# A change to a kernel

A Trainium2 kernel in Tile for eight cores. Each change is traced through the code before it is run; then its result is given, and at the end why.

## The inputs

From the reference program:

~~~python
kernel_name = 'mk_seq_preln_d1_jaxref_r8_6ce528'
_drawn_inputs = setup_float32
def setup_float32(seed: int=0):
    np.random.seed(seed)
    _w = jnp.asarray
    def _L0_attn_setup():
        import jax, jax.numpy as jnp
        import numpy as np
        key = jax.random.key(0)
        ks = jax.random.split(key, 5)
        B, S, D = (1, 512, 256)
        H, Dh = (16, 128)
        scale = 1.0 / np.sqrt(D).astype(np.float32)
        return {'x': jax.random.normal(ks[0], (B, S, D), dtype=jnp.float32), 'W_K': jax.random.normal(ks[1], (H, Dh, D), dtype=jnp.float32) * scale, 'W_Q': jax.random.normal(ks[2], (H, Dh, D), dtype=jnp.float32) * scale, 'W_V': jax.random.normal(ks[3], (H, Dh, D), dtype=jnp.float32) * scale, 'W_O': jax.random.normal(ks[4], (D, H * Dh), dtype=jnp.float32) * scale}
    _L0_attn_in = _L0_attn_setup()
    def _L0_ffn_setup():
        import jax, jax.numpy as jnp
        import numpy as np
        EPS = 1e-08
        def _quantize(w):
            gamma = jnp.mean(jnp.abs(w))
            return jnp.clip(jnp.round(w / (gamma + EPS)), -1.0, 1.0)
        def _bitlinear(x, w):
            return jnp.matmul(x, _quantize(w).T)
        key = jax.random.key(0)
        k1, k2, k3, k4 = jax.random.split(key, 4)
        d, h = (256, 704)
        x = jax.random.normal(k1, (4, 256, d), dtype=jnp.float32)
        w1 = jax.random.normal(k2, (h, d), dtype=jnp.float32)
        w2 = jax.random.normal(k3, (h, d), dtype=jnp.float32)
        w3 = jax.random.normal(k4, (d, h), dtype=jnp.float32)
        return {'x': x, 'w1': w1, 'w2': w2, 'w3': w3}
    _L0_ffn_in = _L0_ffn_setup()
    _d = {'L0_attn_x': _L0_attn_in['x'], 'L0_attn_W_K': _L0_attn_in['W_K'], 'L0_attn_W_Q': _L0_attn_in['W_Q'], 'L0_attn_W_V': _L0_attn_in['W_V'], 'L0_attn_W_O': _L0_attn_in['W_O'], 'L0_ffn_w1': _L0_ffn_in['w1'], 'L0_ffn_w2': _L0_ffn_in['w2'], 'L0_ffn_w3': _L0_ffn_in['w3']}
    _x0 = _d['L0_attn_x']
    _d['L0_attn_x'] = jax.random.normal(jax.random.fold_in(jax.random.key(0), 1), (4, 1024, 256), dtype=_x0.dtype)
    del _x0
    return _d
def setup_float32(seed=0):
    import zlib
    import numpy as np
    out = dict(_drawn_inputs(seed))
    spreads = {}
    factors = {}
    for name, (base, spread) in spreads.items():
        noise = np.random.default_rng([zlib.crc32(name.encode()), seed]).standard_normal(out[name].shape)
        drawn = base * np.exp(spread * noise) if base else spread * noise
        out[name] = jnp.asarray(drawn.astype(out[name].dtype))
    for name, factor in factors.items():
        out[name] = (out[name] * factor).astype(out[name].dtype)
    return out
def setup_inputs():
    return {k: jnp.asarray(v).astype(jnp.bfloat16) for k, v in setup_float32(0).items()}
~~~

## The kernel

This version passes the check below. Lines that stand in the diff are not repeated here, as marked.

~~~python
from concourse import mybir
import concourse.bass as bass
from concourse.libnrt import (
    PhysicalAddress,
    get_dma_mask_from_physical,
    logical_to_physical_core_id,
)
BF = mybir.dt.bfloat16
F32 = mybir.dt.float32
ACTF = mybir.ActivationFunctionType
OP = mybir.AluOpType
AX = mybir.AxisListType
POOL = mybir.EngineType.Pool
GROUP = [list(range(8))]
def input_shard_spec():
    return {
        "L0_attn_x": (("core_a", "core_b"), None, None),
        "L0_attn_W_K": ("hbm", None, None),
        "L0_attn_W_Q": ("hbm", None, None),
        "L0_attn_W_V": ("hbm", None, None),
        "L0_attn_W_O": (None, "hbm"),
    }
def route(arm, rank):
    logical = arm.logical - arm.logical % 8 + rank
    phys = logical_to_physical_core_id(logical, arm.node_id_4, trn_type="TRN2")
    pa = PhysicalAddress.from_phys(phys, node_id=arm.node_id_4)
    return pa.pnc, pa.rid, get_dma_mask_from_physical(arm.pa.phys, phys)
def bits(mask, n=16):
    out = 0
    for e in range(16):
        if mask >> e & 1 and n:
            out |= 1 << e
            n -= 1
# ... lines 34 to 39 stand in the diff
    w1, w2, w3 = (ins["L0_ffn_" + k] for k in ("w1", "w2", "w3"))
    out = outs[0]
    H = 8
    HID = 704
    KO = [0, 128, 256, 384, 512, 576]
    PE = mybir.EngineType.PE
    DVE = mybir.EngineType.DVE
    ACT = mybir.EngineType.Activation
    SC = 1.0 / float(128.0) ** 0.5
# ... lines 49 to 56 stand in the diff
        xs = cp.tile([128, 8, 256], BF, name="xs")
        xv = x[0].rearrange("(t p) d -> p t d", p=128)
        for i in range(4):
            eng = nc.sync if i % 2 == 0 else nc.scalar
            eng.dma_start(out=xs[:, 2 * i : 2 * i + 2, :], in_=xv[:, 2 * i : 2 * i + 2, :])
        wqT = cp.tile([128, 2, H * 128], BF, name="wqT")
        wkT = cp.tile([128, 2, H * 128], BF, name="wkT")
        wvT = cp.tile([128, 2, H * 128], BF, name="wvT")
        woT = cp.tile([128, H, 256], BF, name="woT")
        w1T = cp.tile([128, 2, HID], BF, name="w1T")
        w2T = cp.tile([128, 2, HID], BF, name="w2T")
        w3T = cp.tile([128, 6, 256], BF, name="w3T")
        for src, dst in ((wq, wqT), (wk, wkT), (wv, wvT)):
            nc.sync.dma_start(out=dst[:], in_=src.rearrange("h p d -> (h p) d"), transpose=True)
        nc.sync.dma_start(out=w1T[:], in_=w1[:, :], transpose=True)
        nc.sync.dma_start(out=w2T[:], in_=w2[:, :], transpose=True)
        nc.sync.dma_start(out=w3T[:, 0:5, :], in_=w3[:, 0:640], transpose=True)
        nc.sync.dma_start(out=w3T[:, 5, :], in_=w3[:, 576:704], transpose=True)
        nc.sync.dma_start(out=woT[:], in_=wo[:, :], transpose=True)
        par_s = nc.sync.partition_id() % 2
        par_pe = nc.tensor.partition_id() % 2
        xo = cp.tile([128, 4, 256], BF, name="xo")
        xmv = x[0].rearrange("(c h p) d -> h p c d", h=2, p=128)
        nc.sync.dma_start(
            out=xo[:], in_=xmv[bass.ds(1 - par_s, 1), :, :, :].rearrange("o p c d -> (o p) c d")
        )
        ident = cp.tile([128, 128], BF, name="ident")
        nc.gpsimd.memset(ident[:], 1.0)
        nc.gpsimd.affine_select(
# ... lines 86 to 96 stand in the diff
        qk = cp.tile([128, H, 2, 1024], BF, name="qk")
        V = cp.tile([128, 8, H, 130], BF, name="V")
        nc.gpsimd.memset(V[:, :, :, 128:130], 1.0)
# ... lines 100 to 106 stand in the diff
            p = ps_z.tile([128, 512], F32, name="heat", tag="z")
            for _ in range(n):
                nc.tensor.matmul(p[:], warm[:, 0:128], warm[:], start=True, stop=True)
        def stats(src, dst):
            st = wp.tile([128, 6], F32, name="st", tag="st", bufs=8)
            nc.vector.bn_stats(st[:], src)
            nc.vector.bn_aggr(dst, st[:])
        def normalize(dst, src, mv, rs):
            nc.vector.tensor_scalar(
# ... lines 116 to 130 stand in the diff
        def ln_apply(i):
            t = 2 * i
            normalize(xh[:, t, :], xs[:, t, :], mv1[:, t, :], rs1[:, t : t + 1])
            t = 2 * i + 1
# ... lines 135 to 213 stand in the diff
                znorm[c, h // 2] = wp.tile([128, 2, 2, 128], BF, name="zn", tag="zn", bufs=3)
            zn = znorm[c, h // 2]
            z = ps_z.tile([128, 2, 130], F32, name="z", tag="z")
            for t in range(2):
                n = 2 * c + t + 1
                for j in range(n):
                    e, off, qs = where[c, h, j]
                    o = off + q0 + t * 128 - qs
                    nc.tensor.matmul(
                        z[:, t, 0:129], e[:, o : o + 128], V[:, j, h, 0:129], start=j == 0, stop=j == n - 1
                    )
            nc.vector.reciprocal(rz[:, c, h, :, :], z[:, :, 128:129])
            nc.vector.tensor_tensor(
# ... lines 227 to 239 stand in the diff
                nc.tensor.matmul(
                    p[:], zTs[c][:, h, bass.ds(off, 128)], woT[:, h, :], start=h == 0, stop=h == H - 1
                )
            return p
        def out_theirs(c):
            p = out_rows(c, (1 - par_pe) * 128)
            nc.vector.tensor_tensor(out=send[:, c, :], in0=p[:], in1=xo[:, c, :], op=OP.add)
        mine = {}
        def out_mine(c):
            p = out_rows(c, par_pe * 128)
            if c < 3:
                mine[c] = cp.tile([128, 256], F32, name=f"mine{c}")
                nc.vector.tensor_copy(mine[c][:], p[:])
            else:
                mine[c] = p
        sums = cp.tile([128, 4], F32, name="sums")
# ... lines 256 to 268 stand in the diff
                nc.vector.tensor_scalar(
# ... lines 270 to 282 stand in the diff
            nc.vector.tensor_tensor(out=x1[:], in0=mine[c][:], in1=recv[:, c, :], op=OP.add)
            xn = wp.tile([128, 256], BF, name="xn", tag="xn")
            mv = wp.tile([128, 2], F32, name="mv", tag="mv")
            rs = wp.tile([128, 1], F32, name="rs", tag="rs")
# ... lines 287 to 293 stand in the diff
            xn = ff[c][1]
            pt = ps_m.tile([128, 2, 128], BF, name="pt2", tag="m")
            for d in range(2):
                nc.tensor.transpose(pt[:, d, :], xn[:, d * 128 : d * 128 + 128], ident[:])
# ... lines 298 to 323 stand in the diff
            for k in range(6):
                lo = 64 if k == 5 else 0
                nc.tensor.matmul(y[:], hid[lo:128, k, :], w3T[lo:128, k, :], start=k == 0, stop=k == 5)
            nc.vector.scalar_tensor_tensor(
                out=gat[:, c, 0, :], in0=y[:], scalar=0.5, in1=x1[:], op0=OP.mult, op1=OP.add
            )
        fine = cp.tile([128, 4 * H * 2], F32, name="fine")
        okc = cp.tile([128, 1], F32, name="okc")
        okall = cp.tile([128, 8, 1], F32, name="okall")
        badi = cp.tile([1, 1], mybir.dt.int32, name="badi")
        def count_fine():
            v = rz[:].rearrange("p c h t o -> p (c h t o)")
            nc.vector.tensor_scalar(out=fine[:], in0=v, scalar1=1e-12, scalar2=None, op0=OP.is_ge)
            nc.vector.scalar_tensor_tensor(
                out=fine[:], in0=v, scalar=1e12, in1=fine[:], op0=OP.is_le, op1=OP.mult
            )
            nc.vector.reduce_sum(out=okc[:], in_=fine[:], axis=AX.X)
        def count_bad():
            tot = ps_m.tile([128, 8], F32, name="okt", tag="m")
            nc.tensor.matmul(tot[:], ones_f[:], okall[:].rearrange("p r o -> p (r o)"), start=True, stop=True)
            got = cp.tile([1, 1], F32, name="got")
            nc.vector.reduce_sum(out=got[:], in_=tot[0:1, :], axis=AX.X)
            nc.vector.tensor_scalar(
                out=badi[:], in0=got[:], scalar1=-1.0, scalar2=8.0 * 128 * 64, op0=OP.mult, op1=OP.add
# ... lines 348 to 361 stand in the diff
            )
# ... lines 363 to 371 stand in the diff
                nc.tensor.transpose(pt[:], e[:, j * 128 : j * 128 + 128], ident[:])
                nc.vector.tensor_copy(eT[:, j * 128 : j * 128 + 128], pt[:])
            for j in range(t + 1):
                nc.tensor.matmul(
                    z[:, 0, 0:129], eT[:, j * 128 : j * 128 + 128], V[:, j, h, 0:129], start=j == 0, stop=j == t
                )
            nc.vector.reciprocal(top[:], z[:, 0, 128:129])
            zn = wp.tile([128, 128], BF, name="zx", tag="zx")
            nc.vector.tensor_scalar(out=zn[:], in0=z[:, 0, 0:128], scalar1=top[:], scalar2=None, op0=OP.mult)
            pt = ps_m.tile([128, 128], BF, name="pe", tag="m")
            nc.tensor.transpose(pt[:], zn[:], ident[:])
            nc.vector.tensor_copy(zTs[t // 2][:, h, t % 2 * 128 : t % 2 * 128 + 128], pt[:])
        ov = out.rearrange("b (c h p) d -> c h p b d", h=2, p=128)
        line = []
        def send_exchange(c, arm):
            pid, rid, mask = route(arm, (arm.logical % 8) ^ 1)
            line[0].remote_dma(
                recv[:, c, :], send[:, c, :], remote_sem=line[1][c],
                pid=pid, routing_id=rid, dma_engine_mask=bits(mask),
            )
            line[0].wait_inc(line[1][c], popcount(bits(mask)), acquire=[recv[:, c, :]])
        def send_gather(c, arm):
            me = arm.logical % 8
            if me:
                pid, rid, mask = route(arm, 0)
                line[0].remote_dma(
                    gat[:, c, me, :], gat[:, c, 0, :], remote_sem=line[2][c],
                    pid=pid, routing_id=rid, dma_engine_mask=bits(mask),
                )
            else:
                n = 0
                for r in range(1, 8):
                    logical = arm.logical - arm.logical % 8
                    src = logical_to_physical_core_id(logical + r, arm.node_id_4, trn_type="TRN2")
                    n += popcount(bits(get_dma_mask_from_physical(src, arm.pa.phys)))
                line[0].wait_inc(line[2][c], n, acquire=[gat[:, c, :, :]])
        def talk(xc, gc):
            for arm in tc.SwitchCoreId([POOL]):
                if xc is not None:
                    send_exchange(xc, arm)
                if gc is not None:
                    send_gather(gc, arm)
# ... lines 414 to 494 stand in the diff
                    okall[:], okc[:], remote_sem=cc.sems[8], repeat="R p f -> S p R f"
                )
                cc.wait_inc(cc.sems[8], 16, acquire=[okall[:]])
                count_bad()
                talk(None, 3)
        bad = nc.values_load(badi[0:1, 0:1], min_val=0, max_val=8 * 128 * 64)
        with tc.If(bad > 0):
            for t in range(8):
                for h in range(H):
                    exact(h, t)
            with tc.collective(replica_groups=GROUP, shared_outs=[recv[:], gat[:]], sems=8) as cc:
                line[:] = cc, cc.sems[0:4], cc.sems[4:8]
                for c in range(4):
                    out_theirs(c)
                    talk(c, None)
# ... lines 510 to 515 stand in the diff
~~~

## The check

Each version is built for the chip and then run in the instruction-level simulator with its race detector on. The run must end, and the outputs must be finite and agree with the reference within bounds. A version can fail by a data race, a semaphore race, a deadlock, NaN or inf, wrong values, a read of memory that it has not written, or a refusal by the build. The simulator fills memory that was never written with NaN and refuses most reads of bytes that still belong to an earlier tile. Tile gives a tile its slot at its first write; tiles of one tag take their slots in the order in which the code first writes them, while other ready work may be reordered; a deadlock over slots is found when the kernel is built.

## Change 1, to the kernel above

~~~diff
--- before.py
+++ after.py
@@ -34,6 +34,55 @@
     return out
 def popcount(mask):
     return bin(mask).count("1")
+class Plan:
+    HOP = 0.18
+    def __init__(self, psum):
+        self.tasks, self.done, self.now = [], {}, 0.0
+        self.free = dict(act=0.0, dve=0.0, pool=0.0)
+        self.held = {k: [0.0] * n for k, n in psum.items()}
+    def add(self, name, fn, pe=0.0, after=(), chain=(), psum=None, bufs=1):
+        self.tasks.append((name, fn, pe, after, chain, psum, bufs))
+    def ready(self, task):
+        name, fn, pe, after, chain, psum, bufs = task
+        if any(a not in self.done for a in after):
+            return None
+        at = max([self.done[a] for a in after], default=0.0)
+        if psum:
+            at = max(at, self.held[psum][bufs - 1])
+        return at
+    def emit(self, task):
+        name, fn, pe, after, chain, psum, bufs = task
+        at = max(self.now, self.ready(task)) if pe else self.ready(task)
+        if pe:
+            self.now = at + pe
+            at = self.now
+        picks, first = [], None
+        for step in chain:
+            ends = {e: max(at + self.HOP, self.free.get(e, 0.0)) + us for e, us in step.items()}
+            e = min(ends, key=ends.get)
+            self.free[e] = at = ends[e]
+            first = at if first is None else first
+            if len(step) > 1:
+                picks.append(e)
+        if psum:
+            self.held[psum] = sorted(self.held[psum][bufs:] + [first + self.HOP] * bufs)
+        self.done[name] = at + self.HOP
+        fn(*picks)
+    def run(self):
+        while self.tasks:
+            best = None
+            for task in self.tasks:
+                at = self.ready(task)
+                if at is None:
+                    continue
+                if at <= self.now:
+                    best = (at, task)
+                    break
+                if best is None or at < best[0] - 1e-9:
+                    best = (at, task)
+            assert best, [t[0] for t in self.tasks]
+            self.tasks.remove(best[1])
+            self.emit(best[1])
 def kernel(tc, ins, outs):
     nc = tc.nc
     x, wk, wq, wv, wo = (ins["L0_attn_" + k] for k in ("x", "W_K", "W_Q", "W_V", "W_O"))
@@ -49,8 +98,8 @@
     with (
         tc.sbuf_pool(name="const", bufs=1) as cp,
         tc.sbuf_pool(name="work", bufs=2) as wp,
-        tc.sbuf_pool(name="probs", bufs=14) as pp,
-        tc.psum_pool(name="ps_s", bufs=2) as ps_s,
+        tc.sbuf_pool(name="probs", bufs=30) as pp,
+        tc.psum_pool(name="ps_s", bufs=4) as ps_s,
         tc.psum_pool(name="ps_z", bufs=2) as ps_z,
         tc.psum_pool(name="ps_m", bufs=2) as ps_m,
     ):
@@ -86,11 +135,15 @@
             out=ident[:], in_=ident[:], pattern=[[-1, 128]], compare_op=OP.is_equal,
             fill=0.0, base=0, channel_multiplier=1,
         )
+        tri = cp.tile([128, 2, 128], BF, name="tri")
+        nc.gpsimd.memset(tri[:], 1.0)
+        nc.gpsimd.affine_select(
+            out=tri[:], in_=tri[:], pattern=[[0, 2], [1, 128]], compare_op=OP.is_ge, fill=0.0, base=0,
+            channel_multiplier=-1,
+        )
         ones_f = cp.tile([128, 128], F32, name="ones_f")
         nc.vector.memset(ones_f[:], 1.0)
-        epsc = cp.tile([128, 1], F32, name="epsc")
-        nc.vector.memset(epsc[:], 1e-5)
-        mhalf = cp.tile([128, 1], F32, name="mhalf")
+        mhalf = cp.tile([128, 4], F32, name="mhalf")
         nc.vector.memset(mhalf[:], -0.5)
         warm = cp.tile([128, 512], BF, name="warm")
         nc.vector.memset(warm[:], 0.5)
@@ -100,7 +153,6 @@
         xT = cp.tile([128, 2, 1024], BF, name="xT")
         xh = cp.tile([128, 8, 256], BF, name="xh")
         gat = cp.tile([128, 4, 8, 256], BF, name="gat")
-        nc.gpsimd.memset(gat[:, :, 1:8, :].bitcast(F32), 0.0)
         recv = cp.tile([128, 4, 256], F32, name="recv")
         send = cp.tile([128, 4, 256], F32, name="send")
         def heat(n):
@@ -116,15 +168,15 @@
                 out=dst, in0=src, scalar1=mv[:, 0:1], scalar2=rs, op0=OP.subtract, op1=OP.mult
             )
         mv1 = cp.tile([128, 8, 2], F32, name="mv1")
-        sd1 = cp.tile([128, 8], F32, name="sd1")
+        ve1 = cp.tile([128, 8], F32, name="ve1")
         rs1 = cp.tile([128, 8], F32, name="rs1")
         nb1 = cp.tile([128, 8], F32, name="nb1")
         def ln_stats(g):
             sl = slice(4 * g, 4 * g + 4)
             for t in range(4 * g, 4 * g + 4):
                 stats(xs[:, t, :], mv1[:, t, :])
-            nc.scalar.activation(sd1[:, sl], mv1[:, sl, 1], ACTF.Sqrt, bias=epsc[:])
-            nc.vector.reciprocal(rs1[:, sl], sd1[:, sl])
+            nc.vector.tensor_scalar(out=ve1[:, sl], in0=mv1[:, sl, 1], scalar1=1e-5, scalar2=None, op0=OP.add)
+            nc.gpsimd.tensor_tensor(out=rs1[:, sl], in0=ve1[:, sl], in1=mhalf[:], op=OP.pow)
             nc.vector.scalar_tensor_tensor(
                 out=nb1[:, sl], in0=mv1[:, sl, 0], scalar=-1.0, in1=rs1[:, sl], op0=OP.mult, op1=OP.mult
             )
@@ -135,79 +187,58 @@
             nc.scalar.activation(
                 xh[:, t, :], xs[:, t, :], ACTF.Identity, scale=rs1[:, t : t + 1], bias=nb1[:, t : t + 1]
             )
-        def ln_transpose(i):
+        def ln_transpose(i, eng="dve"):
             pt = ps_m.tile([128, 2, 2, 128], BF, name="pt", tag="m")
             for t in range(2):
                 for c in range(2):
                     nc.tensor.transpose(pt[:, c, t, :], xh[:, 2 * i + t, c * 128 : c * 128 + 128], ident[:])
-            nc.vector.tensor_copy(
-                xT[:, :, 256 * i : 256 * i + 256].rearrange("p c (t q) -> p c t q", t=2), pt[:]
-            )
-        evac_n = [0]
-        def evac(o, i, share=2):
-            evac_n[0] += 1
-            if evac_n[0] % share:
+            evac(eng, xT[:, :, 256 * i : 256 * i + 256].rearrange("p c (t q) -> p c t q", t=2), pt[:])
+        def evac(eng, o, i):
+            if eng == "act":
+                nc.scalar.copy(o, i)
+            else:
                 nc.vector.tensor_copy(o, i)
-            else:
-                nc.scalar.copy(o, i)
-        def proj_qk_big(h):
-            ts, hs = slice(0, 512), slice(h * 128, h * 128 + 128)
-            p = ps_s.tile([128, 2, 512], F32, name="p", tag="s")
-            for w, wT in enumerate((wqT, wkT)):
-                for c in range(2):
-                    nc.tensor.matmul(p[:, w, :], wT[:, c, hs], xT[:, c, ts], start=c == 0, stop=c == 1)
-            evac(qk[:, h, :, ts], p[:])
-        def proj_v_big(t):
-            p = ps_s.tile([128, 2, 512], F32, name="p", tag="s")
-            for g in range(2):
-                for c in range(2):
-                    nc.tensor.matmul(
-                        p[:, g, :], xT[:, c, t * 128 : t * 128 + 128], wvT[:, c, g * 512 : g * 512 + 512],
-                        start=c == 0, stop=c == 1,
-                    )
-            evac(V[:, t, :, 0:128], p[:].rearrange("p g (h e) -> p (g h) e", h=4))
-        def proj_qk(h, w):
-            ts, hs = slice(512, 1024), slice(h * 128, h * 128 + 128)
-            p = ps_m.tile([128, 512], F32, name="pm", tag="m")
+        def proj_qk(h, w, half, eng):
+            ts, hs = slice(512 * half, 512 * half + 512), slice(h * 128, h * 128 + 128)
+            p = ps_s.tile([128, 512], F32, name="p", tag="s")
             for c in range(2):
                 nc.tensor.matmul(p[:], (wqT, wkT)[w][:, c, hs], xT[:, c, ts], start=c == 0, stop=c == 1)
-            evac(qk[:, h, w, ts], p[:])
-        def proj_v(t, g):
-            p = ps_m.tile([128, 512], F32, name="pm", tag="m")
+            evac(eng, qk[:, h, w, ts], p[:])
+        def proj_v(t, g, eng):
+            p = ps_s.tile([128, 512], F32, name="p", tag="s")
             for c in range(2):
                 nc.tensor.matmul(
                     p[:], xT[:, c, t * 128 : t * 128 + 128], wvT[:, c, g * 512 : g * 512 + 512],
                     start=c == 0, stop=c == 1,
                 )
-            evac(V[:, t, g * 4 : g * 4 + 4, 0:128], p[:].rearrange("p (h e) -> p h e", h=4))
+            evac(eng, V[:, t, g * 4 : g * 4 + 4, 0:128], p[:].rearrange("p (h e) -> p h e", h=4))
         rz = cp.tile([128, 4, H, 2, 1], F32, name="rz")
         zTs = [cp.tile([128, H, 256], BF, name=f"zT{c}") for c in range(4)]
         where = {}
         znorm = {}
-        def scores(c, h):
-            q0 = c * 256
-            pieces = [(j, q0, 256) for j in range(2 * c + 1)] + [(2 * c + 1, q0 + 128, 128)]
-            for g0 in range(0, len(pieces), 4):
-                grp = pieces[g0 : g0 + 4]
-                w = sum(p[2] for p in grp)
-                s = ps_s.tile([128, 1024], F32, name="s", tag="s")
-                e = pp.tile([128, 1024], BF, name="e", tag="e")
-                off = 0
-                for j, qs, n in grp:
-                    nc.tensor.matmul(
-                        s[:, off : off + n], qk[:, h, 1, j * 128 : j * 128 + 128],
-                        qk[:, h, 0, qs : qs + n], start=True, stop=True,
+        def scores(c, h, g, eng=None):
+            q0, j0 = c * 256, 2 * g
+            w = 384 if g == c else 512
+            s = ps_s.tile([128, 512], F32, name="s", tag="s")
+            e = pp.tile([128, 512], BF, name="e", tag="e")
+            for i in range(2):
+                skip = 128 if g == c and i else 0
+                nc.tensor.matmul(
+                    s[:, 256 * i : 256 * i + 256 - skip],
+                    qk[:, h, 1, (j0 + i) * 128 : (j0 + i) * 128 + 128],
+                    qk[:, h, 0, q0 + skip : q0 + 256], start=True, stop=True,
+                )
+                where[c, h, j0 + i] = (e, 256 * i, q0 + skip)
+            nc.scalar.activation(e[:, 0:w], s[:, 0:w], ACTF.Exp, scale=SC)
+            if g == c:
+                d = e[:].rearrange("p (i q) -> p i q", i=2)[:, :, 0:128]
+                if eng == "pool":
+                    nc.gpsimd.affine_select(
+                        out=d, in_=d, pattern=[[0, 2], [1, 128]], compare_op=OP.is_ge, fill=0.0, base=0,
+                        channel_multiplier=-1,
                     )
-                    where[c, h, j] = (e, off, qs)
-                    off += n
-                nc.scalar.activation(e[:, 0:w], s[:, 0:w], ACTF.Exp, scale=SC)
-                for j, qs, n in grp:
-                    if j >= 2 * c:
-                        o = where[c, h, j][1]
-                        nc.gpsimd.affine_select(
-                            out=e[:, o : o + 128], in_=e[:, o : o + 128], pattern=[[1, 128]],
-                            compare_op=OP.is_ge, fill=0.0, base=0, channel_multiplier=-1,
-                        )
+                else:
+                    nc.vector.tensor_tensor(out=d, in0=d, in1=tri[:], op=OP.mult)
         def values(c, h):
             q0 = c * 256
             if h % 2 == 0:
@@ -227,13 +258,13 @@
                 out=zn[:, h % 2, :, :], in0=z[:, :, 0:128], in1=rz[:, c, h, :, :].to_broadcast([128, 2, 128]),
                 op=OP.mult,
             )
-        def flip(c, hp):
+        def flip(c, hp, eng):
             zn = znorm[c, hp]
             pt = ps_m.tile([128, 2, 2, 128], BF, name="pt", tag="m")
             for hh in range(2):
                 for t in range(2):
                     nc.tensor.transpose(pt[:, hh, t, :], zn[:, hh, t, :], ident[:])
-            nc.vector.tensor_copy(zTs[c][:, 2 * hp : 2 * hp + 2, :], pt[:].rearrange("p a t q -> p a (t q)"))
+            evac(eng, zTs[c][:, 2 * hp : 2 * hp + 2, :], pt[:].rearrange("p a t q -> p a (t q)"))
         def out_rows(c, off):
             p = ps_m.tile([128, 256], F32, name="po", tag="m")
             for h in range(H):
@@ -256,13 +287,17 @@
         nc.vector.memset(sums[:], 0.0)
         wviews = [w[:].rearrange("p c n -> p (c n)") for w in (w1T, w2T, w3T)]
         th = cp.tile([128, 2, 3], F32, name="th")
-        def quant_scale():
-            junk = cp.tile([128, 6 * 256], BF, name="junk")
-            for i, v in enumerate((wviews[0], wviews[1], wviews[2][:, 0:1280], wviews[2][64:128, 1280:1536])):
-                p, n = v.shape
-                nc.scalar.activation(junk[128 - p : 128, 0:n], v, ACTF.Abs, accum_out=sums[128 - p : 128, i : i + 1])
+        junk = cp.tile([128, 6 * 256], BF, name="junk")
+        def quant_scale(i, eng):
+            v = (wviews[0], wviews[1], wviews[2][:, 0:1280], wviews[2][64:128, 1280:1536])[i]
+            p, n = v.shape
+            acc = sums[128 - p : 128, i : i + 1]
+            if eng == "act":
+                nc.scalar.activation(junk[128 - p : 128, 0:n], v, ACTF.Abs, accum_out=acc)
+            else:
+                nc.vector.reduce_sum(out=acc, in_=v, axis=AX.X, apply_absolute_value=True)
+        def quant_total():
             nc.vector.tensor_tensor(out=sums[:, 2:3], in0=sums[:, 2:3], in1=sums[:, 3:4], op=OP.add)
-        def quant_total():
             tot = ps_m.tile([128, 3], F32, name="tot", tag="m")
             nc.tensor.matmul(tot[:], ones_f[:], sums[:, 0:3], start=True, stop=True)
             for i, sgn in enumerate((0.5, -0.5)):
@@ -270,13 +305,22 @@
                     out=th[:, i, :], in0=tot[:], scalar1=sgn / (HID * 256.0), scalar2=sgn * 1e-8,
                     op0=OP.mult, op1=OP.add,
                 )
-        def quant(i):
+        low = [cp.tile([128, 6 * 256], BF, name=f"low{i}") for i in range(3)]
+        def quant_low(i):
             v = wviews[i]
-            n = v.shape[1]
-            lo = wp.tile([128, 6 * 256], BF, name="lo", tag="lo", bufs=1)
-            nc.vector.tensor_scalar(out=lo[:, 0:n], in0=v, scalar1=th[:, 1, i : i + 1], scalar2=None, op0=OP.is_lt)
+            nc.vector.tensor_scalar(
+                out=low[i][:, 0 : v.shape[1]], in0=v, scalar1=th[:, 1, i : i + 1], scalar2=None, op0=OP.is_lt
+            )
+        def quant_high(i):
+            v = wviews[i]
             nc.vector.tensor_scalar(out=v, in0=v, scalar1=th[:, 0, i : i + 1], scalar2=None, op0=OP.is_gt)
-            nc.vector.tensor_tensor(out=v, in0=v, in1=lo[:, 0:n], op=OP.subtract)
+        def quant_sub(i, k, eng):
+            v = wviews[i]
+            n = v.shape[1] // 2
+            sl = slice(k * n, k * n + n)
+            (nc.gpsimd if eng == "pool" else nc.vector).tensor_tensor(
+                out=v[:, sl], in0=v[:, sl], in1=low[i][:, sl], op=OP.subtract
+            )
         ff = {}
         def ffn_norm(c):
             x1 = wp.tile([128, 256], F32, name="x1", tag="x1")
@@ -287,7 +331,7 @@
             stats(x1[:], mv[:])
             ve = wp.tile([128, 1], F32, name="ve", tag="ve")
             nc.vector.tensor_scalar(out=ve[:], in0=mv[:, 1:2], scalar1=1e-5, scalar2=None, op0=OP.add)
-            nc.gpsimd.tensor_tensor(out=rs[:], in0=ve[:], in1=mhalf[:], op=OP.pow)
+            nc.gpsimd.tensor_tensor(out=rs[:], in0=ve[:], in1=mhalf[:, 0:1], op=OP.pow)
             normalize(xn[:], x1[:], mv, rs[:])
             ff[c] = [x1, xn]
         def ffn_flip(c):
@@ -298,26 +342,25 @@
             xnT = wp.tile([128, 2, 128], BF, name="xnT", tag="xnT")
             nc.vector.tensor_copy(xnT[:], pt[:])
             ff[c].append(xnT)
-        def ffn_up(c):
+        def ffn_up(c, half):
             xnT = ff[c][2]
-            hid = wp.tile([128, 6, 128], BF, name="hid", tag="hid")
-            sg = wp.tile([128, 6, 128], BF, name="sg", tag="sg")
-            hp = [ps_s.tile([128, 8, 128], F32, name=f"hp{i}", tag="s") for i in range(2)]
-            for half in range(2):
-                for dst, wT in zip(hp, (w1T, w2T)):
-                    for k in range(3):
-                        o = KO[3 * half + k]
-                        for d in range(2):
-                            nc.tensor.matmul(
-                                dst[:, 4 * half + k, :], wT[:, d, o : o + 128], xnT[:, d, :],
-                                start=d == 0, stop=d == 1,
-                            )
-                hs, ps = slice(3 * half, 3 * half + 3), slice(4 * half, 4 * half + 3)
-                nc.scalar.activation(sg[:, hs, :], hp[0][:, ps, :], ACTF.Tanh, scale=0.5)
-                nc.vector.scalar_tensor_tensor(
-                    out=hid[:, hs, :], in0=sg[:, hs, :], scalar=1.0, in1=hp[1][:, ps, :], op0=OP.add, op1=OP.mult
-                )
-            ff[c].append(hid)
+            if half == 0:
+                ff[c].append(wp.tile([128, 6, 128], BF, name="hid", tag="hid"))
+                ff[c].append(wp.tile([128, 6, 128], BF, name="sg", tag="sg"))
+            hid, sg = ff[c][3:5]
+            hp = [ps_s.tile([128, 4, 128], F32, name=f"hp{i}", tag="s") for i in range(2)]
+            for dst, wT in zip(hp, (w1T, w2T)):
+                for k in range(3):
+                    o = KO[3 * half + k]
+                    for d in range(2):
+                        nc.tensor.matmul(
+                            dst[:, k, :], wT[:, d, o : o + 128], xnT[:, d, :], start=d == 0, stop=d == 1
+                        )
+            hs = slice(3 * half, 3 * half + 3)
+            nc.scalar.activation(sg[:, hs, :], hp[0][:, 0:3, :], ACTF.Tanh, scale=0.5)
+            nc.vector.scalar_tensor_tensor(
+                out=hid[:, hs, :], in0=sg[:, hs, :], scalar=1.0, in1=hp[1][:, 0:3, :], op0=OP.add, op1=OP.mult
+            )
         def ffn_down(c):
             x1, hid = ff[c][0], ff[c][3]
             y = ps_m.tile([128, 256], F32, name="y", tag="m")
@@ -348,14 +391,14 @@
             )
         def exact(h, t):
             n = 128 * (t + 1)
-            s = ps_s.tile([128, 1024], F32, name="s", tag="s")
+            sc = wp.tile([128, 1024], F32, name="sc", tag="sc", bufs=1)
             for k in range(0, n, 512):
                 m = min(n, k + 512)
+                s = ps_s.tile([128, 512], F32, name="s", tag="s")
                 nc.tensor.matmul(
-                    s[:, k:m], qk[:, h, 0, t * 128 : t * 128 + 128], qk[:, h, 1, k:m], start=True, stop=True
-                )
-            sc = wp.tile([128, 1024], F32, name="sc", tag="sc", bufs=1)
-            nc.vector.tensor_copy(sc[:, 0:n], s[:, 0:n])
+                    s[:, 0 : m - k], qk[:, h, 0, t * 128 : t * 128 + 128], qk[:, h, 1, k:m], start=True, stop=True
+                )
+                nc.vector.tensor_copy(sc[:, k:m], s[:, 0 : m - k])
             nc.gpsimd.affine_select(
                 out=sc[:, n - 128 : n], in_=sc[:, n - 128 : n], pattern=[[-1, 128]],
                 compare_op=OP.is_ge, fill=-1e10, base=0, channel_multiplier=1,
@@ -363,9 +406,9 @@
             top = wp.tile([128, 1], F32, name="top", tag="top")
             nc.vector.reduce_max(out=top[:], in_=sc[:, 0:n], axis=AX.X)
             nc.vector.tensor_scalar(out=top[:], in0=top[:], scalar1=-SC, scalar2=None, op0=OP.mult)
-            e = pp.tile([128, 1024], BF, name="e", tag="e")
+            e = wp.tile([128, 1024], BF, name="ex", tag="ex", bufs=1)
             nc.scalar.activation(e[:, 0:n], sc[:, 0:n], ACTF.Exp, scale=SC, bias=top[:])
-            eT = pp.tile([128, 1024], BF, name="e", tag="e")
+            eT = wp.tile([128, 1024], BF, name="eT", tag="eT", bufs=1)
             z = ps_z.tile([128, 2, 130], F32, name="z", tag="z")
             for j in range(t + 1):
                 pt = ps_m.tile([128, 128], BF, name="pe", tag="m")
@@ -414,81 +457,148 @@
             if gc is not None:
                 gv = gat[:, gc, :, :].rearrange("p (b h) d -> h p b d", h=2)
                 nc.sync.dma_start(out=ov[gc, 0], in_=gv[0])
-                nc.sync.dma_start(out=ov[gc, 1], in_=gv[1])
+                (nc.scalar if gc == 3 else nc.sync).dma_start(out=ov[gc, 1], in_=gv[1])
         with tc.manual_schedule(engines={PE, DVE, ACT}):
             heat(10)
             ln_stats(0)
             ln_apply(0)
             ln_apply(1)
+            heat(4)
             ln_transpose(0)
-            ln_transpose(1)
+            ln_transpose(1, "act")
             heat(1)
+        plan = Plan(dict(s=4, z=2, m=2))
+        F = lambda f, *a: (lambda *picks: f(*a, *picks))
+        OUT = dict(dve=0.593, act=0.478)
+        def p_qk(h, half):
+            for w in range(2):
+                plan.add(
+                    f"qk{w}{h}{half}", F(proj_qk, h, w, half), 0.526, [f"x{half}", f"w{w}"], [OUT], "s"
+                )
+        def p_v(t, g):
+            plan.add(f"v{t}{g}", F(proj_v, t, g), 0.526, [f"x{t // 4}", "w2"], [OUT], "s")
+        def p_attn(c, h):
+            for g in range(c, -1, -1):
+                n = 384 if g == c else 512
+                chain = [dict(act=0.051 + 0.833e-3 * n)]
+                if g == c:
+                    chain.append(dict(pool=0.4, dve=0.25))
+                plan.add(
+                    f"s{c}{h}{g}", F(scores, c, h, g), n / 1950,
+                    [f"qk0{h}{c // 2}", f"qk1{h}{c // 2}"] + [f"qk1{h}0"], chain, "s",
+                )
+            plan.add(
+                f"z{c}{h}", F(values, c, h), 0.066 * (4 * c + 3),
+                [f"s{c}{h}{g}" for g in range(c + 1)] + [f"v{t}{h // 4}" for t in range(2 * c + 2)],
+                [dict(dve=0.2), dict(dve=0.335)], "z",
+            )
+            if h % 2:
+                plan.add(
+                    f"f{c}{h // 2}", F(flip, c, h // 2), 0.264, [f"z{c}{h - 1}", f"z{c}{h}"],
+                    [dict(dve=0.331, act=0.478)], "m",
+                )
+        def p_out(c, gc=None):
+            flips = [f"f{c}{k}" for k in range(4)]
+            plan.add(f"t{c}", F(out_theirs, c), 1.05, flips + ["wo"], [dict(dve=0.335)], "m")
+            plan.add(f"e{c}", F(talk, c, gc), 0, [f"t{c}"] + ([f"d{gc}"] if gc is not None else []), [dict(pool=4.0)])
+            plan.add(f"m{c}", F(out_mine, c), 1.05, flips + ["wo"], [dict(dve=0.335)], "m")
+        def p_norm(c):
+            plan.add(
+                f"n{c}", F(ffn_norm, c), 0, [f"e{c}", f"m{c}"],
+                [dict(dve=0.335), dict(dve=0.335), dict(dve=0.08), dict(dve=0.08), dict(pool=0.6), dict(dve=0.33)],
+            )
+            plan.add(f"b{c}", F(ffn_flip, c), 0.132, [f"n{c}"], [dict(dve=0.25)], "m")
+        def p_ffn(c):
+            for half in range(2):
+                plan.add(
+                    f"u{c}{half}", F(ffn_up, c, half), 0.8, [f"b{c}", "q0", "q1"],
+                    [dict(act=0.371), dict(dve=0.469)], "s", 2,
+                )
+            plan.add(f"d{c}", F(ffn_down, c), 0.79, [f"u{c}0", f"u{c}1", "q2"], [dict(dve=0.335)], "m")
+        def p_scale():
+            for i in range(4):
+                plan.add(f"a{i}", F(quant_scale, i), 0, ["ffw"], [dict(act=1.35, dve=1.55)])
+            plan.add("th", F(quant_total), 0.1, [f"a{i}" for i in range(4)], [dict(dve=0.4)], "m")
+        def p_quant(i):
+            plan.add(f"l{i}", F(quant_low, i), 0, ["th"], [dict(dve=0.56)])
+            plan.add(f"h{i}", F(quant_high, i), 0, [f"l{i}"], [dict(dve=0.56)])
+            for k in range(2):
+                plan.add(f"s{i}{k}", F(quant_sub, i, k), 0, [f"h{i}"], [dict(pool=1.6, dve=0.5)])
+            plan.add(f"q{i}", lambda: None, 0, [f"s{i}{k}" for k in range(2)])
         with tc.manual_schedule(engines={PE}):
-            for h in range(4):
-                proj_qk_big(h)
-            ln_stats(1)
-            ln_apply(2)
-            ln_apply(3)
-            for t in range(4):
-                proj_v_big(t)
-            for h in range(4, 8):
-                proj_qk_big(h)
-            ln_transpose(2)
-            ln_transpose(3)
             with tc.collective(
                 replica_groups=GROUP, shared_outs=[recv[:], gat[:], okall[:]], sems=9
             ) as cc:
                 line[:] = cc, cc.sems[0:4], cc.sems[4:8]
-                F = lambda f, *a: (lambda: f(*a))
-                units = [(c, h) for hp in range(4) for c in (0, 1) for h in (2 * hp, 2 * hp + 1)]
-                fill = {}
-                later = [F(proj_qk, h, w) for h in range(H) for w in range(2)]
-                later += [F(proj_v, t, g) for t in range(4, 8) for g in range(2)]
-                for i, f in enumerate(later):
-                    fill.setdefault(i * 15 // len(later), []).append(f)
-                fill.setdefault(4, []).append(quant_scale)
-                fill.setdefault(12, []).append(quant_total)
-                n0 = len(units)
-                units += [(2, h) for h in range(H)]
-                for i, f in enumerate(
-                    [
-                        F(quant, 0),
-                        F(out_theirs, 0), F(talk, 0, None), F(out_mine, 0), F(quant, 1),
-                        F(out_theirs, 1), F(talk, 1, None), F(out_mine, 1), F(quant, 2),
-                        F(ffn_norm, 0), F(ffn_flip, 0), F(ffn_up, 0), F(ffn_down, 0),
-                        F(ffn_norm, 1), F(ffn_flip, 1), F(ffn_up, 1),
-                    ]
-                ):
-                    fill.setdefault(n0 + 3 + i // 3, []).append(f)
-                n1 = len(units)
-                units += [(3, h) for h in range(H)]
-                for i, f in (
-                    (0, F(ffn_down, 1)), (3, F(out_theirs, 2)), (3, F(talk, 2, 0)), (4, F(out_mine, 2)),
-                    (6, F(ffn_norm, 2)), (7, F(ffn_flip, 2)), (7, F(talk, None, 1)), (8, F(ffn_up, 2)), (9, F(ffn_down, 2)),
-                ):
-                    fill.setdefault(n1 + i, []).append(f)
-                LAG = 2
-                for i in range(len(units) + LAG + 1):
-                    if i < len(units):
-                        scores(*units[i])
-                    fs = fill.get(i, [])
-                    for f in fs[: (len(fs) + 1) // 2]:
-                        f()
-                    if 0 <= i - LAG < len(units):
-                        values(*units[i - LAG])
-                    for f in fs[(len(fs) + 1) // 2 :]:
-                        f()
-                    k = i - LAG - 1
-                    if 0 <= k < len(units) and units[k][1] % 2 == 1:
-                        flip(units[k][0], units[k][1] // 2)
-                out_theirs(3)
-                talk(3, 2)
-                out_mine(3)
-                heat(10)
-                ffn_norm(3)
+                plan.done.update(x0=0.0, w0=0.0, w1=1.9, w2=4.2, ffw=14.0, wo=20.0)
+                p_qk(0, 0)
+                p_qk(1, 0)
+                plan.add("ls", F(ln_stats, 1), 0, [], [dict(dve=1.8), dict(pool=0.6)])
+                plan.add("la", lambda: (ln_apply(2), ln_apply(3)), 0, ["ls"], [dict(dve=0.8), dict(act=1.0)])
+                for t in range(4):
+                    p_v(t, 0)
+                p_qk(2, 0)
+                p_qk(3, 0)
+                for i in (2, 3):
+                    plan.add(f"lt{i}", F(ln_transpose, i), 0.264, ["la"], [dict(dve=0.331, act=0.478)], "m")
+                plan.add("x1", lambda: None, 0, ["lt2", "lt3"])
+                plan.add(
+                    "clear", lambda: nc.gpsimd.memset(gat[:, :, 1:8, :].bitcast(F32), 0.0), 0, ["la"],
+                    [dict(pool=3.0)],
+                )
+                for h in range(4):
+                    p_attn(0, h)
+                    p_attn(1, h)
+                for t in range(4):
+                    p_v(t, 1)
+                for h in range(4, 8):
+                    p_qk(h, 0)
+                for h in range(4, 8):
+                    p_attn(0, h)
+                    p_attn(1, h)
+                for t in range(4, 8):
+                    p_v(t, 0)
+                for h in range(4):
+                    p_qk(h, 1)
+                p_scale()
+                p_attn(2, 0)
+                p_attn(2, 1)
+                p_out(0)
+                p_quant(0)
+                p_attn(2, 2)
+                p_attn(2, 3)
+                p_out(1)
+                p_quant(1)
+                for t in range(4, 8):
+                    p_v(t, 1)
+                for h in range(4, 8):
+                    p_qk(h, 1)
+                p_norm(0)
+                p_quant(2)
+                p_attn(2, 4)
+                p_attn(2, 5)
+                p_norm(1)
+                p_ffn(0)
+                p_attn(2, 6)
+                p_attn(2, 7)
+                p_ffn(1)
+                p_attn(3, 0)
+                p_attn(3, 1)
+                p_out(2, 0)
+                for h in range(2, 5):
+                    p_attn(3, h)
+                plan.add("g1", F(talk, None, 1), 0, ["e2"], [dict(pool=3.0)])
+                p_norm(2)
+                for h in range(5, 8):
+                    p_attn(3, h)
+                p_out(3)
+                p_ffn(2)
+                plan.add("n3", F(ffn_norm, 3), 0, ["e3", "m3"], [dict(dve=1.5)])
+                plan.add("g2", F(talk, None, 2), 0, ["n3", "d2"], [dict(pool=3.0)])
+                plan.run()
                 ffn_flip(3)
-                heat(1)
-                ffn_up(3)
+                ffn_up(3, 0)
+                ffn_up(3, 1)
                 ffn_down(3)
                 count_fine()
                 cc.remote_dma_broadcast_einops(
@@ -510,6 +620,7 @@
                     out_mine(c)
                     ffn_norm(c)
                     ffn_flip(c)
-                    ffn_up(c)
+                    ffn_up(c, 0)
+                    ffn_up(c, 1)
                     ffn_down(c)
                     talk(None, c)
~~~

### Trace

1. Hunks, in order.
- `Plan` is new: a host-side list scheduler that decides the order in which the Python closures run. It touches no memory itself.
- Pools: `probs` goes from 14 to 30 buffers and `ps_s` from 2 to 4.
- Constants: `tri` added, `epsc` dropped, `mhalf` widened to `[128, 4]`.
- The `gat[:, :, 1:8, :]` memset leaves the setup.
- `ln_stats`: Sqrt plus reciprocal become an add and a GpSimd `pow`.
- `ln_transpose`, `evac`, `proj_qk`, `proj_v`: 512-column PSUM tiles of tag `s`, engine picked by the plan.
- `scores`: one pair of key blocks per `e` tile `[128, 512]`, with a mask by Pool or by `tri`.
- `flip` takes `eng` and `quant_total` the add of `sums`; `quant_scale`, `quant_low`, `quant_high`, `quant_sub`: split, with `low0..2` constant.
- `ffn_norm` uses `mhalf[:, 0:1]`; `ffn_up` is split by half.
- `exact`: a 512-column `s`, with `ex` and `eT` in `wp`.
- `talk`: one output DMA moves to the scalar queue.
- Main body: planned tasks, `clear` among them, inside `tc.collective`; the fallback calls `ffn_up` twice.

2. PSUM. `s` is `[128,512]` F32 = 2048 B, one bank, times 4. `z` is 2*130*4 = 1040 B, one bank, times 2. Tag `m` needs at most 2048 B, times 2. The sum is 8 banks, which fits. `hp` is 4*128*4 = 2048 B, so two of them take two `s` slots.

3. SBUF, in bytes per partition. Constants: xs 4096, wq/wk/wv 12288, wo 4096, w1/w2 5632, w3 3072, xo 2048, qk 32768, V 16640, xT 4096, xh 4096, gat 16384, recv and send 8192, zT 16384, junk 3072, low 9216, mine 3072, about 4000 of small tiles: near 149000. Work: about 22000. Probs: 30*1024 = 30720. The total is near 202000 against about 208 KiB, a margin above 5 KiB.

4. Is the new `e` layout right? For c=0, g=0: `w = 384`. i=0 writes `s[:, 0:256]` for queries 0..255; i=1 has `skip = 128` and writes `s[:, 256:384]` for queries 128..255. `where` holds offsets (0, q0) and (256, q0+128). In `values`, t=1, j=1: o = 256+0+128-128 = 256. For c=3, g=1, j=3, t=1: o = 256+128 = 384, within 512. The mask view `e[:].rearrange(...)[:, :, 0:128]` covers columns 0:128 and 256:384, exactly the two diagonal blocks. `tri[p, i, q]` is 1 where q - p >= 0, which matches the Pool form. Columns 384:512 stay unwritten and no `o` reaches them. Values are right.

5. Does any accumulation lose a partial sum in a shared bank? In `scores` each matmul is a whole group. In `ffn_up` each k finishes d=0,1 before the next `start`, and a start clears bits, not data. Closed.

6. New operands. `pow` on GpSimd takes `ve1[:, sl]`, `mhalf[:]` and `rs1[:, sl]`, all `[128,4]` F32 in SBUF. `quant_sub` on GpSimd has SBUF operands only, and every PSUM evacuation picks `act` or `dve`, as the GpSimd rule demands. In `quant_scale`, i=3 starts both operands at partition 64, and `sums` is zeroed first. `low[i]` is written over 0:n before the halves of `quant_sub` read it; h{i} follows l{i}, and both subs follow h{i}.

7. Plan names and picks. `s{i}{k}` has two digits, scores have three, so there is no clash. Two-way steps give one pick each, matching `eng` in `proj_*`, `flip`, `ln_transpose`, `quant_*`; non-diagonal `scores` get none and default to None. All `after` names exist or sit in `plan.done`.

8. Could PE order deadlock on `e`, which the plan does not model? A score needs one of 4 `s` slots, so at most 4 exps are pending; a head's `z` stands right after its scores and wins once ready. Heads have 1 to 4 tiles, and the V tiles they need are listed earlier, so live tiles should stay well below 30. For `m`: `mine[3]` keeps its slot until `ffn_norm(3)`, which the plan does not model, but that norm waits on recv, not on d2, so nothing cycles.

9. Does `g1`, with `after=["e2"]` only, ever precede d1, which writes `gat[:, 1, 0, :]`? e2 waits on t2 and d0 and carries `pool=4.0`. d1's tasks stand earlier in the list; n1 becomes ready when e1 ends, long before d0, which itself needs n0, u0 and q2. u1 needs two free `s` slots, which open during each 0.7 to 1 us `values` or 1.05 us output matmul group. d1 very probably comes first; the order is not guaranteed by a dependency.

10. The moved memset. Previously `nc.gpsimd.memset(gat[:, :, 1:8, :].bitcast(F32), 0.0)` stood before `tc.collective(... shared_outs=[recv[:], gat[:], okall[:]] ...)`. Now `plan.add("clear", ...)` runs in `plan.run()`, inside the `with`, after `la`. Who else writes these bytes? `send_gather` on rank me≥1 does `remote_dma(gat[:, c, me, :], gat[:, c, 0, :], ...)` into rank 0. On rank 0, `gat[:, 0, 2, :]` is thus written by its own Pool memset and by rank 2's DMA.

11. What orders rank 2's write after rank 0's memset? Rank 2's chain is: its recv from rank 3 (`(arm.logical % 8) ^ 1`), its norm, ffn, then the send. Rank 3 likewise hears only from rank 2. No semaphore from rank 0 raised after its memset reaches ranks 2 to 7 before the gather. Rank 1 gets rank 0's exchange, but the other six do not. The okall broadcast comes after gathers 0, 1 and 2.

12. Could the collective's own entry order it? Peers wait for a collective's ready signals. If they state that earlier accesses of `shared_outs` are finished, they cover a memset traced before the `with`, as in the old place, but not one traced inside. Rank 0's only printed local order is its Pool program and `line[0].wait_inc(line[2][c], n, acquire=[gat[:, c, :, :]])`, which stands on the receiver after the arrival and holds no sender back. The planned gap of tens of microseconds is time, not order. The local write of `gat[:, c, 0, :]` inside the collective is no precedent, since no peer writes slot 0. The Trainium skill does not say where ready signals are placed.

13. Remaining places. `exact` copies each 512 piece before its slot is reused, and `ex` and `eT` are separate tags. The scalar-queue output DMA only adds an issuing engine; Tile supplies its waits.

14. Weighing. Arithmetic, space, PSUM and slots hold up. g1 before d1 is a small risk. The memset of a shared output inside the collective, unordered with the remote writes of ranks 2 to 7 into rank 0, is present on every schedule unless the ready signal comes late enough to include it. The forecast is a data race on `gat`.

Verdict before the run: it fails with a data race (chance of passing: 36 in 100).

### Result

The version failed with a data race.

~~~text
concourse.bass_interp.WorkerRaceCondition: Worker process crashed during simulation: 1 (exit code 1)
Worker 1 raised bass_rust.RaceCondition: Multi-core race on gat_155: prior op issued by core 0, current op issued by core 3 (detected on core 0)
WRITE(gat_155) without proper synchronization with prior op WRITE(gat_155) which is core 0 Pool instruction #13, but this WRITE is only synchronized with core 0 Pool instructions through #6.
Prior Instruction I-314 :  PL Memset wait:S[DMAHOSTGEN0_88]>=16 out=[dt.float32@gat_155_set+128:[[4096, 128], [1024, 4], [1, 896]]] mode=Const constant=0  update:S[Pool_88]++1 layer=timed_kernel
Current Instruction I-3373 :  PL RemoteDMAHostgenTriggerAnt out=[dt.bfloat16@gat_155_set+768:[[8192, 128], [1, 256]]] in=[dt.bfloat16@gat_155_set:[[8192, 128], [1, 256]]] local_sem_update=SyncUpdate(sync_type='semaphore', id=122, ant_name='DMAHOSTGEN0_88', update_mode='sem-add-imm', update_value=16, update_reg=None) dma_engine_masks=[65535] alu_ops=[0] n_srcs=[1] n_dsts=[1] dst_core_ids=[4] dst_routing_ids=[0] dst_write_sems=[105] dst_write_sem_names=['collective_4_88'] src_core_ids=[256] src_read_sems=[256] src_read_sem_names=['']  layer=timed_kernel
Prior Instruction Traceback:
File "kernel.py", line 598, in kernel
plan.run()
File "kernel.py", line 85, in run
self.emit(best[1])
File "kernel.py", line 70, in emit
fn(*picks)
File "kernel.py", line 546, in <lambda>
"clear", lambda: nc.gpsimd.memset(gat[:, :, 1:8, :].bitcast(F32), 0.0), 0, ["la"],
Current Instruction Traceback:
File "kernel.py", line 598, in kernel
plan.run()
~~~

## Trying a fix

Steps 10 to 12 found this: core 0's Memset I-314, Pool #13, races with core 3's RemoteDMA I-3373 into gat slot 3, ordered only after core 0 Pool #6. The memset must be traced before tc.collective; just before it keeps it behind ln_stats(0).

~~~diff
--- before.py
+++ after.py
@@ -527,4 +527,5 @@
             plan.add(f"q{i}", lambda: None, 0, [f"s{i}{k}" for k in range(2)])
         with tc.manual_schedule(engines={PE}):
+            nc.gpsimd.memset(gat[:, :, 1:8, :].bitcast(F32), 0.0)
             with tc.collective(
                 replica_groups=GROUP, shared_outs=[recv[:], gat[:], okall[:]], sems=9
@@ -543,8 +544,4 @@
                     plan.add(f"lt{i}", F(ln_transpose, i), 0.264, ["la"], [dict(dve=0.331, act=0.478)], "m")
                 plan.add("x1", lambda: None, 0, ["lt2", "lt3"])
-                plan.add(
-                    "clear", lambda: nc.gpsimd.memset(gat[:, :, 1:8, :].bitcast(F32), 0.0), 0, ["la"],
-                    [dict(pool=3.0)],
-                )
                 for h in range(4):
                     p_attn(0, h)
~~~

Traced before the collective, the memset is an earlier access of a shared output, which the ready signal should cover, as in the passing kernel. No memory is added. Dropping the planned 3.0 of Pool time can change mask picks and task order. Remaining risks are g1, which names e2 but not d1, and a second race that the first fault hid. The repair probably passes. Chance of passing: 84 in 100.

The patched version passed the check.

The run confirms that the race is gone once the memset is traced before the collective; it was not run on a chip. This cures the fault and gives up the planned placement of `clear` after `la`. The fix's "keeps it behind ln_stats(0)" is not guaranteed: the block lists `engines={PE}`, so ready Pool work may be reordered. Its "must be traced before tc.collective" is too strict: a signal from rank 0, raised after the clear and waited for by each sender before its gather, would also order the writes. `g1`, with `after=["e2"]` alone, still deserves `d1`.

## Why change 1 failed

The rule comes from the message: a peer's write into a buffer must be synchronised with the owner's earlier write of the same bytes. The clear inside this collective has no signal raised after it that reaches ranks 2 to 7 before their first gathers.

Before the change the memset stood in setup, ahead of `with tc.collective`, where the collective's entry signal, likely the one the checker counts, could cover it.

On a chip only the checker objects, as readers of this failure found: the clear is early Pool work, and the gather follows attention, exchange and FFN. Nothing printed guarantees that gap; chip not run.

The trace in hindsight. Steps 10 to 12 decided it. A line of step 1 is false, without weight for the verdict: it puts `ln_transpose` among the tiles of tag `s`, but its `pt` stays in `ps_m` with tag `m`, and its first two calls have their engine fixed in the code, not picked by the plan. Step 12's condition about the ready signals was a guess; the message settles that the peer's knowledge stops before the memset, though it does not name the signal. Step 9's doubt, `g1` before d1, concerns lines that the patched version keeps, and that version passed; an order forced by a dependency is still absent there.

To carry over. When a local initialisation of a buffer in `shared_outs` moves from before the collective to inside it, check for each remote writer of the same bytes which signal from the owner, raised after that initialisation, reaches it before its write.
